# A change to a kernel

A Trainium2 kernel in raw Bass. Each change is traced through the code before it is run; then its result is given, and at the end why.

## The inputs

The reference program's inputs, by name, type and shape:

~~~text
x: float32 [16, 128, 128]
cond_1024: float32 [16, 128]
ctx_768: float32 [16, 128, 96]
L0_xcond_ln1_w: float32 [128]
L0_xcond_ln1_b: float32 [128]
L0_xcond_g1_w: float32 [128, 128]
L0_xcond_g1_b: float32 [128]
L0_xcond_b1_w: float32 [128, 128]
L0_xcond_b1_b: float32 [128]
L0_xcond_ln2_w: float32 [128]
L0_xcond_ln2_b: float32 [128]
L0_xcond_g2_w: float32 [128, 128]
L0_xcond_g2_b: float32 [128]
L0_xcond_b2_w: float32 [128, 128]
L0_xcond_b2_b: float32 [128]
L0_xcond_sa_wq: float32 [128, 1024]
L0_xcond_sa_wkv: float32 [128, 2048]
L0_xcond_sa_wo: float32 [1024, 128]
L0_xcond_sa_bo: float32 [128]
L0_xcond_ca_lnc_w: float32 [96]
L0_xcond_ca_lnc_b: float32 [96]
L0_xcond_ca_wq: float32 [128, 1024]
L0_xcond_ca_wkv: float32 [96, 2048]
L0_xcond_ca_wo: float32 [1024, 128]
L0_xcond_ca_bo: float32 [128]
L0_xcond_ff_w1: float32 [128, 512]
L0_xcond_ff_b1: float32 [512]
L0_xcond_ff_w2: float32 [512, 128]
L0_xcond_ff_b2: float32 [128]
L1_xcond_W_ada: float32 [128, 768]
L1_xcond_b_ada: float32 [768]
L1_xcond_W_qkv: float32 [128, 384]
L1_xcond_b_qkv: float32 [384]
L1_xcond_W_proj: float32 [128, 128]
L1_xcond_b_proj: float32 [128]
L1_xcond_W_ctx: float32 [96, 128]
L1_xcond_b_ctx: float32 [128]
L1_xcond_W_q: float32 [128, 128]
L1_xcond_W_k: float32 [128, 128]
L1_xcond_W_v: float32 [128, 128]
L1_xcond_W_out: float32 [128, 128]
L1_xcond_b_out: float32 [128]
L1_xcond_W_fc1: float32 [128, 512]
L1_xcond_b_fc1: float32 [512]
L1_xcond_W_fc2: float32 [512, 128]
L1_xcond_b_fc2: float32 [128]
L2_xcond_n1_w: float32 [128, 256]
L2_xcond_n1_b: float32 [256]
L2_xcond_n2_w: float32 [128, 256]
L2_xcond_n2_b: float32 [256]
L2_xcond_n3_w: float32 [128, 256]
L2_xcond_n3_b: float32 [256]
L2_xcond_q1: float32 [128, 1024]
L2_xcond_k1: float32 [128, 1024]
L2_xcond_v1: float32 [128, 1024]
L2_xcond_o1_w: float32 [1024, 128]
L2_xcond_o1_b: float32 [128]
L2_xcond_q2: float32 [128, 1024]
L2_xcond_k2: float32 [96, 1024]
L2_xcond_v2: float32 [96, 1024]
L2_xcond_o2_w: float32 [1024, 128]
L2_xcond_o2_b: float32 [128]
L2_xcond_ff_w1: float32 [128, 1024]
L2_xcond_ff_b1: float32 [1024]
L2_xcond_ff_w2: float32 [512, 128]
L2_xcond_ff_b2: float32 [128]
L3_xcond_adaln_w: float32 [1152, 128]
L3_xcond_adaln_b: float32 [1152]
L3_xcond_qn_w: float32 [8]
L3_xcond_qn_b: float32 [8]
L3_xcond_kn_w: float32 [8]
L3_xcond_kn_b: float32 [8]
L3_xcond_ca_in_w: float32 [384, 128]
L3_xcond_ca_in_b: float32 [384]
L3_xcond_ca_out_w: float32 [128, 128]
L3_xcond_ca_out_b: float32 [128]
L3_xcond_cond_w: float32 [128, 96]
L3_xcond_cond_b: float32 [128]
L3_xcond_w1: float32 [512, 128]
L3_xcond_w3: float32 [512, 128]
L3_xcond_w2: float32 [128, 512]
~~~

## The kernel

This version passes the check below. Parts that the changes do not touch are left out, as marked.

~~~python
import concourse.bass as bass
from concourse import mybir
from contextlib import ExitStack
import numpy as np
S, N, D, CD = 16, 128, 128, 96
H, DH, HD = 16, 64, 8
MID = H * DH
PAIRS = S // 2
BANKS, BANK = 8, 512
T4 = 4
KIND = ["rope", "rope", "ff", "small", "small", "ff", "flat", "flat", "ff", "small", "small", "ff"]
CROSS = [False, True, False] * 4
LAST = len(KIND) - 1
EPS = [1e-5] * 3 + [1e-6] * 3 + [1e-5] * 3 + [1e-6] * 3
EPS_CTX = 1e-5
EPS_HEAD = 1e-6
MODPAIR = [0, 0, 1, 2, 3, 4, 5, 6, 7, 8, 9, 10]
NMOD = 11
L3_SELF, L3_CROSS, L3_FF = 9, 10, 11
L2_FF = 8
VEC = {n: i for i, n in enumerate(
    ["ln1_w", "ln1_b", "ln2_w", "ln2_b"]
# ... lines 23 to 25 left out
ROW = {n: i for i, n in enumerate(
    ["o0", "o1", "o2", "o3", "o4", "o5", "o6", "o7", "o8", "o10", "bv1", "bv3", "g0", "g1", "g2"])}
OUT_ROW = ["o0", "o1", "o2", "o3", "o4", "o5", "o6", "o7", "o8", None, "o10", None]
# ... lines 29 to 33 left out
NCONST = _c
RING = 6
HOP = 0.2
TABLE_LOAD = 1.3
LEAD = 7.5
PE, DVE, ACTE, POOL = "TensorE", "VectorE", "ScalarE", "GpSimd"
def steps_of(b, par):
    k = KIND[b]
    out = []
    def add(engine, step, cost, *after):
        out.append(((engine, step, b, par), cost, [a if len(a) == 4 else (*a, b, par) for a in after]))
    add(DVE, "stats", 0.75 if b else 1.5, *([(DVE, "sum", b - 1, par)] if b else []))
    add(POOL, "power", 0.4 if b else 0.8, (DVE, "stats"))
    add(DVE, "norm", 0.3, (POOL, "power"))
    add(PE, "T", 0.15, (DVE, "norm"))
    add(DVE, "T", 0.25, (PE, "T"))
    if k in ("rope", "flat"):
        source = (DVE, "T")
        if k == "rope" and CROSS[b]:
# ... lines 53 to 63 left out
                add(DVE, n, 0.6, (PE, n))
        for i in range(4):
            add(PE, f"VW{i}", 0.9, source, (DVE, "T"))
            add(ACTE, f"VW{i}", 0.55, (PE, f"VW{i}"))
        for i in range(2):
            q = [(ACTE, f"{n}T{i}") if k == "rope" else (DVE, f"{n}{i}") for n in "QK"]
            add(PE, f"S{2 * i}", 1.75, *q)
    elif k == "small":
        if b == L3_SELF:
            add(PE, "HC", 0.25, (DVE, "T"))
            add(DVE, "HC", 0.5, (PE, "HC"))
            add(PE, "VAR", 0.25, (DVE, "HC"))
            add(DVE, "heads", 4.5, (PE, "VAR"))
            add(PE, "G", 0.9, (PE, "T"))
            add(DVE, "G", 0.5, (PE, "G"))
            add(PE, "V", 0.15, (DVE, "T"))
            ready = (DVE, "heads")
        else:
# ... lines 82 to 84 left out
                add(DVE, "C", 0.25, (PE, "C"))
                source = (DVE, "C")
            add(PE, "QK", 0.5, (DVE, "T"), source)
            add(DVE, "QK", 1.2, (PE, "QK"))
            add(PE, "V", 0.25, (DVE, "T"), source)
            ready = (DVE, "QK")
        add(DVE, "V", 0.9, (PE, "V"))
# ... lines 92 to 111 left out
        return out
    for g in range(4):
        s = f"S{g // 2 * 2}" if k != "small" else f"S{g}"
        add(DVE, f"max{g}", 0.65, (PE, s))
        add(ACTE, f"exp{g}", 1.45, (DVE, f"max{g}"))
        add(DVE, f"rcp{g}", 0.12, (ACTE, f"exp{g}"))
        add(POOL, f"prob{g}", 1.05, (DVE, f"rcp{g}"))
        add(PE, f"PT{g}", 0.45, (POOL, f"prob{g}"), *([(PE, ["QT0", "QT1", "KT0", "KT1"][g])] if k == "rope" else []))
        add(DVE, f"PT{g}", 0.65, (PE, f"PT{g}"))
        values = (DVE, "V") if k == "small" else (ACTE, f"VW{g}")
        add(PE, f"MX{g}", 0.45 if k == "small" else 0.9, (DVE, f"PT{g}"), values, *([(PE, f"MX{g - 1}")] if g else []))
    if k == "small":
# ... lines 124 to 129 left out
def units_of(key):
    _, step, b, par = key
    if step[0] == "S" and KIND[b] != "small":
        return [step, f"S{int(step[1]) + 1}"]
    if step[:2] == "MX":
        return ["PV"] if step == "MX0" else []
    return [step]
def unit_read(key):
    engine, step, b, par = key
    if engine in (PE, POOL) or step in ("stats", "norm") or step[:3] in ("max", "rcp"):
        return None
    if step[:3] == "exp":
        return "S" + step[3]
    if step == "heads":
        return "VAR"
    if step == "sum":
        return "D" if KIND[b] == "ff" else "PJ" if KIND[b] == "small" else "PV"
    if engine == ACTE and b == L3_FF:
        return None
    return step
def table_of(key):
    engine, step, b, _ = key
    if engine != ACTE or step[0] not in "eU":
        return None
    return {2: "gelu", 5: "gelu_tanh", 8: "gelu"}.get(b, "exp")
def schedule():
    cost, after, users, way = {}, {}, {}, {}
    for par in range(2):
# ... lines 158 to 163 left out
    def length(key):
        if key not in way:
            way[key] = cost[key] + max([length(u) + HOP for u in users.get(key, [])], default=0)
        return way[key]
# ... lines 168 to 196 left out
        _, key, start, banks = best
        e, _, b, par = key
# ... lines 199 to 214 left out
def is_rope_product(key):
    return key[0] == DVE and KIND[key[2]] == "rope" and key[1] in ("Q0", "Q1", "K0", "K1")
ORDER, BANK_OF = schedule()
UNIT, PER_TURN = {}, [0] * BANKS
# ... lines 219 to 223 left out
SETUP_UNITS = 17
SETUP = [(SETUP_UNITS - b + BANKS - 1) // BANKS for b in range(BANKS)]
def signals_of(engine, step, b):
    if step in ("stats", "power", "norm"):
        return {step: 1 if b else 2}
    if step[:3] in ("max", "rcp"):
        return {step[:3]: 1}
    if engine == POOL:
        return {"prob" if step[0] == "p" else "rotated": 1}
    if engine == DVE and step == "HC":
        return {"squares": 1}
    if step == "heads":
        return {"heads": 1}
    if engine == DVE and step == "V":
        return {"values": 1}
    if engine == ACTE and step == "U0" and b == L3_FF:
        return {"tanh": 1}
    return {}
AT, TOTAL = {}, {}
for _engine in ORDER:
    for _, _step, _b, _par in ORDER[_engine]:
        for _n, _k in signals_of(_engine, _step, _b).items():
            TOTAL[_n] = TOTAL.get(_n, 0) + _k
            AT[_n, _step, _b, _par] = TOTAL[_n]
ROPE = [_key for _key in ORDER[DVE] if is_rope_product(_key)]
DVE_STEPS = 108
WEIGHTS = ["wq0", "wk0", "cq0", "ck0", "f10", "f20",
           "qkv1", "proj1", "ctx1", "cqkv1", "out1", "f11", "f21",
           "wq2", "wk2", "cq2", "ck2", "f12", "f22",
           "gate3", "cond3", "cqkv3", "out3", "f13", "f23"]
LAYER_OF = {n: int(n[-1]) for n in WEIGHTS}
LAYER_COUNT = [sum(l == i for l in LAYER_OF.values()) for i in range(4)]
def tile_of(g, j):
    return DH * (g % 2), T4 * (g // 2) + j
def build(nc, x, ctx, ctx_t, cond_t, vecs, lnc, rows, consts, setup_w, w, out):
    fp32 = mybir.dt.float32
    int32 = mybir.dt.int32
    ALU = mybir.AluOpType
    ACT = mybir.ActivationFunctionType
    AX = mybir.AxisListType.X
    stack = ExitStack()
    with stack:
        def sb(name, *shape):
            return stack.enter_context(nc.sbuf_tensor(name, list(shape), fp32))
        def sem(name):
            return stack.enter_context(nc.semaphore(name))
        W = {n: sb("w_" + n, *a.shape) for n, a in w.items()}
        M = {n: sb("m_" + n, r, H * D) for n, r in (("sa0", D), ("ca0", CD), ("sa2", D), ("ca2", CD))}
        C = sb("consts", 128, NCONST)
        V = sb("vecs", 128, len(VEC))
        LNC = sb("lnc", CD, 2)
        R = sb("rows", 128, len(ROW) * D)
        mod = sb("mod", 128, S, 2 * NMOD)
        condT = sb("condT", 128, S)
        siluT = sb("siluT", 128, S)
# ... lines 279 to 282 left out
        def pair(name, *shape):
            return [sb(f"{name}{p}", *shape) for p in range(2)]
        xin = pair("xin", N, D)
        cin = pair("cin", N, CD)
        ctxT = pair("ctxT", CD, N)
        X = pair("X", N, D)
        xb = pair("xb", N, D)
        gb = pair("gb", N, D)
        xn = pair("xn", N, D)
        cn = pair("cn", N, CD)
        hT = pair("hT", D, N)
        kvT = pair("kvT", D, N)
        modc = pair("modc", 128, 2 * NMOD)
        cb = pair("cb", 128, N)
        gates = pair("gates", N, 3 * D)
        st = pair("st", 128, 2, 6)
        mv = pair("mv", 128, 2, 2)
        ve = pair("ve", 128, 2)
        rstd = pair("rstd", 128, 2)
# ... lines 302 to 307 left out
        VW = pair("VW", N, H * D)
        E = pair("E", N, H, N)
        PT = pair("PT", N, H * N)
# ... lines 311 to 324 left out
        for n, src in setup_w.items():
# ... lines 326 to 334 left out
        ps = stack.enter_context(nc.psum_tensor("ps", [128, BANKS, BANK], fp32))
# ... lines 336 to 340 left out
        x_loaded = [sem(f"x_loaded{p}") for p in range(2)]
# ... lines 342 to 345 left out
        signal = {n: sem(n + "_ready") for n in (
            "stats",
            "power",
            "norm",
            "rotated",
            "max",
# ... lines 352 to 354 left out
            "heads",
            "values",
            "tanh")}
        dve_step = sem("dve_step")
        out_ready = [sem(f"out_ready{p}") for p in range(2)]
        out_done = [sem(f"out_done{p}") for p in range(2)]
        def bank(u, a=0, b=BANK):
            return ps[:, u[0], a:b]
        def c(name):
            return C[:, CONST[name]]
        def v(name):
            return V[:, VEC[name]:VEC[name] + 1]
        def row(name, n=1):
            return R[:, ROW[name] * D:(ROW[name] + n) * D]
        def written(u):
            return SETUP[u[0]] + u[1] + 1
        def vacant(u):
            return SETUP[u[0]] + u[1]
        def latest_first(*units):
            return sorted(units, reverse=True)
        waited = {}
        def fresh(eng, semaphore, count):
            covered = waited.get((eng, semaphore.name), 0) >= count
            if not covered:
                waited[eng, semaphore.name] = count
            return not covered
        block = stack.enter_context(nc.Block())
        @block.sync
        def _(sp):
            def at(dram, i):
                return dram[bass.ds(i, 1)].rearrange("a n d -> (a n) d")
            sp.dma_start(condT[:, :], cond_t).then_inc(small_loaded, 16)
            sp.dma_start(V[:, :], vecs).then_inc(small_loaded, 16)
            sp.dma_start(stage["mod_lin"], setup_w["mod_lin"]).then_inc(setup_loaded["mod"], 16)
            sp.dma_start(stage["mod_silu"], setup_w["mod_silu"]).then_inc(setup_loaded["mod"], 16)
            for n in ("sa0", "ca0", "sa2", "ca2"):
                for k in ("vt_", "wo_"):
                    sp.dma_start(stage[k + n], setup_w[k + n].rearrange("(t p) i -> p t i", t=8))\
                      .then_inc(setup_loaded[n], 16)
                if n == "sa0":
                    sp.dma_start(C[:, :], consts).then_inc(small_loaded, 16)
                    sp.dma_start(LNC[:, :], lnc).then_inc(small_loaded, 16)
                    sp.dma_start(R[:, :], rows.partition_broadcast(128)).then_inc(small_loaded, 16)
                    for p in range(2):
                        sp.dma_start(xin[p][:, :], x[p]).then_inc(x_loaded[p], 16)
                        sp.dma_start(cin[p][:, :], ctx[p]).then_inc(x_loaded[p], 16)
            for n in W:
                sp.dma_start(W[n][:], w[n]).then_inc(layer_loaded[LAYER_OF[n]], 16)
            for p in range(2):
                sp.dma_start(ctxT[p][:, :], ctx_t[p]).then_inc(ctxT_loaded[p], 16)
            with sp.Fori(0, PAIRS - 1) as it:
                read = [sp.snap(it * TOTAL["norm"] + AT["norm", "norm", 0, p]) for p in range(2)]
                stored = sp.snap(it * 16 + 16)
                produced = sp.snap(it + 1)
                this = [it * 2 + p for p in range(2)]
                following = [it * 2 + (2 + p) for p in range(2)]
                for p in range(2):
                    sp.wait_ge(signal["norm"], read[p])
                    sp.dma_start(xin[p][:, :], at(x, following[p])).then_inc(x_loaded[p], 16)
                    sp.dma_start(cin[p][:, :], at(ctx, following[p])).then_inc(x_loaded[p], 16)
                for p in range(2):
                    sp.wait_ge(out_ready[p], produced)
                    sp.dma_start(at(out, this[p]), X[p][:, :]).then_inc(out_done[p], 16)
                for p in range(2):
                    sp.wait_ge(out_done[p], stored)
                    sp.dma_start(ctxT[p][:, :], at(ctx_t, following[p])).then_inc(ctxT_loaded[p], 16)
            for p in range(2):
                sp.wait_ge(out_ready[p], PAIRS)
                sp.dma_start(out[S - 2 + p], X[p][:, :]).then_inc(out_done[p], 16)
            for p in range(2):
                sp.wait_ge(out_done[p], 16 * PAIRS)
        @block.tensor
        def _(pe):
            mm = nc.tensor.matmul
            def set_up():
                pe.wait_ge(small_loaded, 16 * 5)
                pe.wait_ge(setup_loaded["mod"], 32)
                pe.wait_ge(silu_ready, 1)
                lin = silu = 0
                for i in range(22):
                    if i < 4 or 10 <= i < 16:
                        lhs, rhs, lin = stage["mod_lin"][:, lin * D:(lin + 1) * D], condT, lin + 1
                    else:
                        lhs, rhs, silu = stage["mod_silu"][:, silu * D:(silu + 1) * D], siluT, silu + 1
                    last = mm(ps[:, 0, i * S:(i + 1) * S], lhs, rhs[:, :], start=True, stop=True)
                last.then_inc(bank_full[0], 1)
                u = 1
                for n in ("sa0", "ca0", "sa2", "ca2"):
                    pe.wait_ge(setup_loaded[n], 32)
                    rows_ = M[n].shape[0]
                    for g in (0, 2):
                        for i in range(2):
                            if u + i >= BANKS:
                                pe.wait_ge(bank_drained[(u + i) % BANKS], (u + i) // BANKS)
                        for j in range(T4):
                            for i in range(2):
                                p0, t = tile_of(g + i, j)
                                last = mm(ps[0:rows_, (u + i) % BANKS, j * D:(j + 1) * D],
                                          stage["vt_" + n][p0:p0 + DH, t, :], stage["wo_" + n][p0:p0 + DH, t, :],
                                          start=True, stop=True)
                                if j == T4 - 1:
                                    last.then_inc(bank_full[(u + i) % BANKS], 1)
                        u += 2
            def step_of(it, step, b, par):
# ... lines 459 to 463 left out
                    if fresh(pe, bank_drained[unit[0]], vacant(unit)):
                        pe.wait_ge(bank_drained[unit[0]], it * PER_TURN[unit[0]] + vacant(unit))
                if step == "T":
                    count = AT["norm", "norm", b, par] - (1 if b == 0 else 0)
                    if fresh(pe, signal["norm"], count):
                        pe.wait_ge(signal["norm"], it * TOTAL["norm"] + count)
                    nc.tensor.transpose(bank(u, 0, N), xn[par][:, :], c("ident")).then_inc(bank_full[u[0]], 1)
                    if b % 3 == 0 and par == first_par[b]:
                        pe.wait_ge(layer_loaded[b // 3], 16 * LAYER_COUNT[b // 3])
                elif step == "CT":
                    count = AT["norm", "norm", 0, par]
                    if fresh(pe, signal["norm"], count):
                        pe.wait_ge(signal["norm"], it * TOTAL["norm"] + count)
                    nc.tensor.transpose(ps[0:CD, u[0], 0:N], cn[par][:, :], c("ident")).then_inc(bank_full[u[0]], 1)
                elif step == "C":
                    t = UNIT[b - 1, par, "T"]
# ... lines 480 to 484 left out
                elif step == "G":
                    mm(bank(u, 0, 3 * D), cb[par][:, :], W["gate3"][:, :], start=True, stop=True).then_inc(bank_full[u[0]], 1)
                elif step in ("Q0", "Q1", "K0", "K1"):
                    k_of_context = step[0] == "K" and k == "rope" and CROSS[b]
# ... lines 489 to 636 left out
        def _(act):
            def set_up():
                act.wait_ge(small_loaded, 16 * 5)
                nc.scalar.activation(silu_t[:, 0:S], condT[:, :], ACT.Tanh, scale=0.5).then_inc(silu_in, 1)
                u = 1
                for n in ("sa0", "ca0", "sa2", "ca2"):
                    r = M[n].shape[0]
                    for g in range(4):
                        act.wait_ge(bank_full[u % BANKS], u // BANKS + 1)
                        nc.scalar.activation(M[n][:, g * BANK:(g + 1) * BANK], ps[0:r, u % BANKS, :], ACT.Copy)\
                          .then_inc(bank_drained[u % BANKS], 1)
                        u += 1
            def step_of(it, step, b, par):
                if step[:3] == "exp":
                    g = int(step[3])
                    u = UNIT[b, par, f"S{g}"]
                    count = AT["max", f"max{g}", b, par]
                    if fresh(act, signal["max"], count):
                        act.wait_ge(signal["max"], it * TOTAL["max"] + count)
                    for j in range(T4):
                        h = T4 * g + j
                        last = nc.scalar.activation(E[par][:, h, :], bank(u, j * N, (j + 1) * N), ACT.Exp,
                                                    bias=negmax[par][:, h:h + 1],
                                                    accum_out=sums[par][:, h:h + 1])
                    last.then_inc(bank_drained[u[0]], 1)
                    return
                u = UNIT[b, par, step]
                if fresh(act, bank_full[u[0]], written(u)):
                    act.wait_ge(bank_full[u[0]], it * PER_TURN[u[0]] + written(u))
                if step[:2] == "VW":
                    i = int(step[2])
                    nc.scalar.activation(VW[par][:, i * BANK:(i + 1) * BANK], bank(u), ACT.Copy).then_inc(bank_drained[u[0]], 1)
                elif step[:2] in ("QT", "KT"):
                    half = int(step[2])
                    dst = (qT if step[0] == "Q" else kT)[par]
                    nc.scalar.activation(dst[:, T4 * half:T4 * half + T4, :],
                                               bank(u).rearrange("p (t n) -> p t n", t=T4), ACT.Copy).then_inc(bank_drained[u[0]], 1)
                elif b < L2_FF:
                    f, name = (ACT.Gelu, "ff1_0_") if b == 2 else (ACT.Gelu_apprx_tanh, "fc1_")
                    for t in range(T4):
                        last = nc.scalar.activation(hid[par][:, t, :], bank(u, t * N, (t + 1) * N), f,
                                                    bias=v(f"{name}{t}"))
                    last.then_inc(bank_drained[u[0]], 1)
                elif b == L2_FF:
                    for t in range(T4):
                        last = nc.scalar.activation(act_out[par][:, t, :], bank(u, t * N, (t + 1) * N), ACT.Gelu,
                                                    bias=v(f"ff1_2_{T4 + t}"))
                    last.then_inc(bank_drained[u[0]], 1)
                else:
                    nc.scalar.activation(act_out[par], bank(u).rearrange("p (t n) -> p t n", t=T4), ACT.Tanh,
                                         scale=0.5).then_inc(signal["tanh"], 1)
            set_up()
            with act.Fori(0, PAIRS) as it:
                for _, step, b, par in ORDER[ACTE]:
                    step_of(it, step, b, par)
        @block.gpsimd
        def _(pool):
            tt = nc.gpsimd.tensor_tensor
            def step_of(it, step, b, par):
                if step == "power":
                    for k in range(1 if b else 2):
                        count = AT["stats", "stats", b, par] - (0 if b else 1 - k)
                        if fresh(pool, signal["stats"], count):
                            pool.wait_ge(signal["stats"], it * TOTAL["stats"] + count)
                        tt(rstd[par][:, k:k + 1], ve[par][:, k:k + 1], c("neghalf"), ALU.pow)\
                            .then_inc(signal["power"], 1)
                elif step[0] == "R":
                    n = step[1:]
                    m = ROPE.index((DVE, n, b, par))
                    t = UNIT[b, par, n]
                    if fresh(pool, bank_drained[t[0]], written(t)):
                        pool.wait_ge(bank_drained[t[0]], it * PER_TURN[t[0]] + written(t))
                    which, half = "QK".index(n[0]), int(n[1])
                    tt(rot[par][:, which, half * BANK:(half + 1) * BANK],
                       prod[:, m % 2, 0, :], prod[:, m % 2, 1, :], ALU.add).then_inc(signal["rotated"], 1)
                else:
                    g = int(step[4])
                    count = AT["rcp", f"rcp{g}", b, par]
                    if fresh(pool, signal["rcp"], count):
                        pool.wait_ge(signal["rcp"], it * TOTAL["rcp"] + count)
                    e = E[par][:, T4 * g:T4 * g + T4, :]
                    tt(e, e, rinv[par][:, T4 * g:T4 * g + T4].unsqueeze(2).broadcast_to([N, T4, N]),
                       ALU.mult).then_inc(signal["prob"], 1)
            pool.wait_ge(small_loaded, 16 * 5)
            with pool.Fori(0, PAIRS) as it:
                for _, step, b, par in ORDER[POOL]:
                    step_of(it, step, b, par)
        @block.vector
        def _(dve):
            tt, ts = nc.vector.tensor_tensor, nc.vector.tensor_scalar
            steps = [0]
            loop = [None]
            residual = [None, None]
            def step(ins):
                ins.then_inc(dve_step, 1)
                steps[0] += 1
                return steps[0]
            def after(n):
                dve.wait_ge(dve_step, loop[0] * DVE_STEPS + n)
            def set_up():
                n = [0]
                def link(ins):
                    ins.then_inc(setup_step, 1)
                    n[0] += 1
                    dve.wait_ge(setup_step, n[0])
                dve.wait_ge(small_loaded, 16 * 5)
                dve.wait_ge(silu_in, 1)
                link(nc.vector.scalar_tensor_tensor(out=silu_t[:, S:2 * S], in0=silu_t[:, 0:S], scalar=1.0,
                                                    in1=condT[:, :], op0=ALU.add, op1=ALU.mult))
                ts(siluT[:, :], silu_t[:, S:2 * S], 0.5, None, ALU.mult).then_inc(silu_ready, 1)
                link(ts(qn_scaled[:, :], V[:, VEC["qn_w"]:VEC["qn_w"] + 2], float(HD) ** -0.5, None, ALU.mult))
                dve.wait_ge(bank_full[0], 1)
                last = tt(raw[:, :, :], ps[:, 0, 0:22 * S].rearrange("p (i s) -> p i s", s=S),
                          V[:, VEC["raw0"]:VEC["raw0"] + 22].unsqueeze(2).broadcast_to([128, 22, S]), ALU.add)
                last.then_inc(bank_drained[0], 1)
                dve.wait_ge(bank_drained[0], 1)
                for i in range(2):
                    g, s = raw[:, 2 * i, :], raw[:, 2 * i + 1, :]
                    lw, lb = v(f"ln{i + 1}_w"), v(f"ln{i + 1}_b")
                    link(ts(g, g, 1.0, None, ALU.add))
                    ts(mod[:, :, 2 * i], g, lw, None, ALU.mult)
                    link(ts(g, g, lb, None, ALU.mult))
                    link(tt(mod[:, :, 2 * i + 1], g, s, ALU.add))
                for j in range(2, NMOD):
                    scale, shift = (2 * j, 2 * j + 1) if 5 <= j < 8 else (2 * j + 1, 2 * j)
                    ts(mod[:, :, 2 * j], raw[:, scale, :], 1.0, None, ALU.add)
                    last = nc.vector.tensor_copy(mod[:, :, 2 * j + 1], raw[:, shift, :])
                link(last)
            def stats(it, b, par):
                if b == 0:
                    dve.wait_ge(x_loaded[par], it * 32 + 32)
                    nc.vector.tensor_copy(modc[par][:, :],
                                          mod[:, bass.ds(it * 2 + par, 1), :].rearrange("p a m -> p (a m)"))
                    nc.vector.tensor_copy(cb[par][:, :], siluT[:, bass.ds(it * 2 + par, 1)].broadcast_to([128, N]))
                xt = X[par] if b else xin[par]
                todo = [(xt, 0, EPS[b])] + ([(cin[par], 1, EPS_CTX)] if b == 0 else [])
                for src, i, _ in todo:
                    n = step(nc.vector.bn_stats(st[par][:, i, :], src[:, :]))
                after(n)
                if b == L3_CROSS:
                    n = step(tt(gb[par][:, :], gates[par][:, D:2 * D], row(OUT_ROW[b]), ALU.mult))
                elif OUT_ROW[b] is None:
                    n = step(nc.vector.tensor_copy(xb[par][:, :], xt[:, :]))
                else:
                    n = step(tt(xb[par][:, :], xt[:, :], row(OUT_ROW[b]), ALU.add))
                for _, i, _ in todo:
                    m = step(nc.vector.bn_aggr(mv[par][:, i, :], st[par][:, i, :]))
                if b == L3_CROSS:
                    after(n)
                    n = step(tt(xb[par][:, :], xt[:, :], gb[par][:, :], ALU.add))
                residual[par] = n
                after(m)
                for _, i, eps in todo:
                    ts(ve[par][:, i:i + 1], mv[par][:, i, 1:2], eps, None, ALU.add).then_inc(signal["stats"], 1)
            def norm(it, b, par):
                todo = [(X[par] if b else xin[par], xn[par], 0)] + ([(cin[par], cn[par], 1)] if b == 0 else [])
                for src, dst, i in todo:
                    count = AT["power", "power", b, par] - (len(todo) - 1 - i)
                    if fresh(dve, signal["power"], count):
                        dve.wait_ge(signal["power"], it * TOTAL["power"] + count)
                    ts(dst[:, :], src[:, :], mv[par][:, i, 0:1], rstd[par][:, i:i + 1], ALU.subtract, ALU.mult)\
                        .then_inc(signal["norm"], 1)
            def heads(it, b, par):
                u = UNIT[b, par, "VAR"]
                if fresh(dve, bank_full[u[0]], written(u)):
                    dve.wait_ge(bank_full[u[0]], it * PER_TURN[u[0]] + written(u))
                ts(hve[par], bank(u, 0, N), EPS_HEAD, None, ALU.add).then_inc(bank_drained[u[0]], 1)
                if fresh(dve, bank_drained[u[0]], written(u)):
                    dve.wait_ge(bank_drained[u[0]], it * PER_TURN[u[0]] + written(u))
                y, a = hrs[par], hk[par]
                after(step(ts(a.bitcast(int32), hve[par].bitcast(int32), 1, None, ALU.logical_shift_right)))
                after(step(ts(y.bitcast(int32), a.bitcast(int32), -1.0, float(0x5F3759DF), ALU.mult, ALU.add)))
                for _ in range(3):
                    after(step(tt(a, y, y, ALU.mult)))
                    after(step(nc.vector.scalar_tensor_tensor(out=a, in0=a, scalar=-0.5, in1=hve[par],
                                                              op0=ALU.mult, op1=ALU.mult)))
                    after(step(nc.vector.scalar_tensor_tensor(out=y, in0=a, scalar=1.5, in1=y,
                                                              op0=ALU.add, op1=ALU.mult)))
                after(step(tt(hz[par], hc[par], y, ALU.mult)))
                ts(qT[par][:, 0, :], hz[par], qn_scaled[:, 0:1], qn_scaled[:, 1:2], ALU.mult, ALU.add)
                after(step(ts(hk[par], hz[par], v("kn_w"), v("kn_b"), ALU.mult, ALU.add)))
                for j in range(T4):
                    last = ts(kT[par][:, j, :], hk[par], c("rowmask")[:, j:j + 1], None, ALU.mult)
                last.then_inc(signal["heads"], 1)
            def residual_sum(it, b, par):
                k = KIND[b]
                u = UNIT[b, par, "D" if k == "ff" else "PJ" if k == "small" else "PV"]
                if fresh(dve, bank_full[u[0]], written(u)):
                    dve.wait_ge(bank_full[u[0]], it * PER_TURN[u[0]] + written(u))
                after(residual[par])
                if b == 0:
                    dve.wait_ge(ctxT_loaded[par], it * 16 + 16)
                if b < L3_SELF:
                    tt(X[par][:, :], bank(u, 0, D), xb[par][:, :], ALU.add).then_inc(bank_drained[u[0]], 1)
                    if fresh(dve, bank_drained[u[0]], written(u)):
                        dve.wait_ge(bank_drained[u[0]], it * PER_TURN[u[0]] + written(u))
                else:
                    i = b - L3_SELF
                    nc.vector.scalar_tensor_tensor(
                        out=res[par], in0=bank(u, 0, D), scalar=0.5 if b == L3_FF else 1.0,
                        in1=gates[par][:, i * D:(i + 1) * D], op0=ALU.mult, op1=ALU.mult).then_inc(bank_drained[u[0]], 1)
                    if fresh(dve, bank_drained[u[0]], written(u)):
                        dve.wait_ge(bank_drained[u[0]], it * PER_TURN[u[0]] + written(u))
# ... lines 840 to 842 left out
                    else:
                        after(step(ins))
            def read(it, n, b, par):
                k = KIND[b]
                u = UNIT[b, par, n]
# ... lines 848 to 907 left out
                elif n == "HC":
                    nc.vector.tensor_copy(hc[par], bank(u, 0, N)).then_inc(bank_drained[u[0]], 1)
                    if fresh(dve, bank_drained[u[0]], written(u)):
                        dve.wait_ge(bank_drained[u[0]], it * PER_TURN[u[0]] + written(u))
                    tt(hsq[par], hc[par], hc[par], ALU.mult).then_inc(signal["squares"], 1)
                elif n[:2] == "PT":
                    g = int(n[2])
                    nc.vector.tensor_copy(PT[par][:, g * BANK:(g + 1) * BANK], bank(u)).then_inc(bank_drained[u[0]], 1)
                elif n == "PV":
                    nc.vector.tensor_copy(outT[par][:, :], bank(u, 0, N)).then_inc(bank_drained[u[0]], 1)
                elif b == L2_FF:
                    t = UNIT[b, par, "U1"]
# ... lines 920 to 926 left out
                elif n == "U0":
                    nc.vector.scalar_tensor_tensor(
                        out=mid[par].rearrange("p t n -> p (t n)"), in0=act_out[par].rearrange("p t n -> p (t n)"),
                        scalar=1.0, in1=bank(u), op0=ALU.add, op1=ALU.mult).then_inc(bank_drained[u[0]], 1)
                else:
                    t = UNIT[b, par, "U0"]
                    if fresh(dve, bank_drained[t[0]], written(t)):
                        dve.wait_ge(bank_drained[t[0]], it * PER_TURN[t[0]] + written(t))
                    tt(hid[par].rearrange("p t n -> p (t n)"), mid[par].rearrange("p t n -> p (t n)"), bank(u),
                             ALU.mult).then_inc(bank_drained[u[0]], 1)
            def step_of(it, name, b, par):
                if name == "stats":
                    stats(it, b, par)
                elif name == "norm":
                    norm(it, b, par)
                elif name == "heads":
                    heads(it, b, par)
                elif name == "sum":
                    residual_sum(it, b, par)
                elif name[:3] == "max":
                    g = int(name[3])
                    u = UNIT[b, par, f"S{g}"]
                    if fresh(dve, bank_full[u[0]], written(u)):
                        dve.wait_ge(bank_full[u[0]], it * PER_TURN[u[0]] + written(u))
                    nc.vector.tensor_reduce(negmax[par][:, T4 * g:T4 * g + T4],
                                            bank(u).rearrange("p (h m) -> p h m", h=T4), AX, ALU.max,
                                            negate=True).then_inc(signal["max"], 1)
                elif name[:3] == "rcp":
                    g = int(name[3])
                    t = UNIT[b, par, f"S{g}"]
                    if fresh(dve, bank_drained[t[0]], written(t)):
                        dve.wait_ge(bank_drained[t[0]], it * PER_TURN[t[0]] + written(t))
                    hs = slice(T4 * g, T4 * g + T4)
                    nc.vector.reciprocal(rinv[par][:, hs], sums[par][:, hs]).then_inc(signal["rcp"], 1)
                else:
                    read(it, name, b, par)
            set_up()
            with dve.Fori(0, PAIRS) as it:
                loop[0] = it
                for _, name, b, par in ORDER[DVE]:
                    step_of(it, name, b, par)
            assert steps[0] == DVE_STEPS, steps[0]
def constants():
    t = np.zeros((128, NCONST), np.float32)
    p = np.arange(128)
    t[:, CONST["ident"]] = np.eye(128)
    mean8 = (p[:, None] // HD == p[None, :] // HD) / HD
    t[:, CONST["mean8"]] = mean8
    t[:, CONST["center"]] = np.eye(128) - mean8
    member = (p[:, None] // HD) % T4 == np.arange(T4)[None, :]
    t[:, CONST["rowmask"]] = member
    t[:, CONST["colmask"]] = member.T.reshape(1, -1)
    inv = (1.0 / np.float32(10000.0) ** (np.arange(0, DH, 2, dtype=np.float32) / np.float32(DH))).astype(np.float32)
    ang = np.arange(N, dtype=np.float32)[:, None] * inv[None, :]
    cos = np.repeat(np.cos(ang), 2, axis=1)
    sin = np.stack([-np.sin(ang), np.sin(ang)], axis=-1).reshape(N, DH)
    scale = float(DH) ** -0.5
    t[:, CONST["cosk"]], t[:, CONST["sink"]] = cos, sin
    t[:, CONST["cosq"]], t[:, CONST["sinq"]] = cos * scale, sin * scale
    t[:, CONST["neghalf"]] = -0.5
    return t
def laid_out(a):
# ... lines 989 to 993 left out
    t16 = lambda v: np.tile(v, H)
# ... lines 995 to 1025 left out
def kernel(**inputs):
# ... lines 1027 to 1031 left out
    def declare(group, prefix):
        aps = {}
        for name, a in group.items():
            a = np.ascontiguousarray(a)
            arrays[prefix + name] = a
            aps[name] = nc.dram_tensor(prefix + name, a.shape, mybir.dt.from_np(a.dtype), kind="ExternalInput").ap()
        return aps
    m, s, r = declare(main, "in_"), declare(setup_w, "set_"), declare({n: w[n] for n in WEIGHTS}, "res_")
    out = nc.dram_tensor("out_x", (S, N, D), mybir.dt.float32, kind="ExternalOutput").ap()
# ... lines 1041 to 1043 left out
~~~

## The check

Each version is built for the chip and then run in the instruction-level simulator with its race detector on. The run must end, and the outputs must be finite and agree with the reference within bounds. A version can fail by a data race, a semaphore race, a deadlock, NaN or inf, wrong values, a read of memory that it has not written, or a refusal by the build. The simulator fills memory that was never written with NaN and refuses most reads of bytes that still belong to an earlier tile. The race detector takes semaphore waits and drains, with what follows from them, as order. Queue order serves between TensorE's matmuls and transposes, except in the row-tile case below; on another engine it does not order a compute instruction's write after an earlier compute instruction's read, whatever the distance. It also counts as data races, when nothing orders them, two engines on one PSUM bank and 32-partition quadrant, reads included; two matmuls from different row tiles of one tiling mode into one bank and quadrant; and two Pool instructions in which different Q7 cores both read or both write the same 16 partitions, the cores being counted from each operand's start partition. A wait on an engine's compute instruction covers its earlier compute instructions. Most reads of SBUF or PSUM bytes last written under another tensor's name are refused, padding included.

## Change 1, to the kernel above

~~~diff
--- before.py
+++ after.py
@@ -42,11 +42,13 @@
     out = []
     def add(engine, step, cost, *after):
         out.append(((engine, step, b, par), cost, [a if len(a) == 4 else (*a, b, par) for a in after]))
-    add(DVE, "stats", 0.75 if b else 1.5, *([(DVE, "sum", b - 1, par)] if b else []))
-    add(POOL, "power", 0.4 if b else 0.8, (DVE, "stats"))
-    add(DVE, "norm", 0.3, (POOL, "power"))
-    add(PE, "T", 0.15, (DVE, "norm"))
-    add(DVE, "T", 0.25, (PE, "T"))
+    add(DVE, "stats", 0.85 if b else 1.4, (DVE, "sum", b - 1 if b else LAST, par))
+    add(POOL, "power", 0.5 if b else 1.0, (DVE, "stats"))
+    add(DVE, "norm", 0.3 if b else 0.6, (POOL, "power"))
+    if b == 0:
+        add(DVE, "mods", 0.2)
+    add(PE, "T", 0.12, *([(DVE, "norm")] if b else []))
+    add(DVE, "T", 0.32, (PE, "T"), *([] if b else [(DVE, "mods")]))
     if k in ("rope", "flat"):
         source = (DVE, "T")
         if k == "rope" and CROSS[b]:
@@ -64,16 +66,16 @@
                 add(DVE, n, 0.6, (PE, n))
         for i in range(4):
             add(PE, f"VW{i}", 0.9, source, (DVE, "T"))
-            add(ACTE, f"VW{i}", 0.55, (PE, f"VW{i}"))
+            add(ACTE, f"VW{i}", 0.5, (PE, f"VW{i}"))
         for i in range(2):
             q = [(ACTE, f"{n}T{i}") if k == "rope" else (DVE, f"{n}{i}") for n in "QK"]
             add(PE, f"S{2 * i}", 1.75, *q)
     elif k == "small":
         if b == L3_SELF:
             add(PE, "HC", 0.25, (DVE, "T"))
-            add(DVE, "HC", 0.5, (PE, "HC"))
+            add(DVE, "HC", 0.55, (PE, "HC"))
             add(PE, "VAR", 0.25, (DVE, "HC"))
-            add(DVE, "heads", 4.5, (PE, "VAR"))
+            add(DVE, "heads", 5.5, (PE, "VAR"))
             add(PE, "G", 0.9, (PE, "T"))
             add(DVE, "G", 0.5, (PE, "G"))
             add(PE, "V", 0.15, (DVE, "T"))
@@ -85,7 +87,7 @@
                 add(DVE, "C", 0.25, (PE, "C"))
                 source = (DVE, "C")
             add(PE, "QK", 0.5, (DVE, "T"), source)
-            add(DVE, "QK", 1.2, (PE, "QK"))
+            add(DVE, "QK", 1.4, (PE, "QK"))
             add(PE, "V", 0.25, (DVE, "T"), source)
             ready = (DVE, "QK")
         add(DVE, "V", 0.9, (PE, "V"))
@@ -112,12 +114,12 @@
         return out
     for g in range(4):
         s = f"S{g // 2 * 2}" if k != "small" else f"S{g}"
-        add(DVE, f"max{g}", 0.65, (PE, s))
-        add(ACTE, f"exp{g}", 1.45, (DVE, f"max{g}"))
+        add(DVE, f"max{g}", 0.6, (PE, s))
+        add(ACTE, f"exp{g}", 1.4, (DVE, f"max{g}"))
         add(DVE, f"rcp{g}", 0.12, (ACTE, f"exp{g}"))
-        add(POOL, f"prob{g}", 1.05, (DVE, f"rcp{g}"))
+        add(POOL, f"prob{g}", 1.0, (DVE, f"rcp{g}"))
         add(PE, f"PT{g}", 0.45, (POOL, f"prob{g}"), *([(PE, ["QT0", "QT1", "KT0", "KT1"][g])] if k == "rope" else []))
-        add(DVE, f"PT{g}", 0.65, (PE, f"PT{g}"))
+        add(DVE, f"PT{g}", 0.6, (PE, f"PT{g}"))
         values = (DVE, "V") if k == "small" else (ACTE, f"VW{g}")
         add(PE, f"MX{g}", 0.45 if k == "small" else 0.9, (DVE, f"PT{g}"), values, *([(PE, f"MX{g - 1}")] if g else []))
     if k == "small":
@@ -136,7 +138,7 @@
     return [step]
 def unit_read(key):
     engine, step, b, par = key
-    if engine in (PE, POOL) or step in ("stats", "norm") or step[:3] in ("max", "rcp"):
+    if engine in (PE, POOL) or step in ("stats", "norm", "mods") or step[:3] in ("max", "rcp"):
         return None
     if step[:3] == "exp":
         return "S" + step[3]
@@ -225,7 +227,9 @@
 SETUP = [(SETUP_UNITS - b + BANKS - 1) // BANKS for b in range(BANKS)]
 def signals_of(engine, step, b):
     if step in ("stats", "power", "norm"):
-        return {step: 1 if b else 2}
+        return {step: 1} if b else {}
+    if step == "mods":
+        return {}
     if step[:3] in ("max", "rcp"):
         return {step[:3]: 1}
     if engine == POOL:
@@ -355,6 +359,7 @@
             "heads",
             "values",
             "tanh")}
+        first = {n: [sem(f"first_{n}{p}") for p in range(2)] for n in ("stats", "power", "norm")}
         dve_step = sem("dve_step")
         out_ready = [sem(f"out_ready{p}") for p in range(2)]
         out_done = [sem(f"out_done{p}") for p in range(2)]
@@ -403,13 +408,13 @@
             for p in range(2):
                 sp.dma_start(ctxT[p][:, :], ctx_t[p]).then_inc(ctxT_loaded[p], 16)
             with sp.Fori(0, PAIRS - 1) as it:
-                read = [sp.snap(it * TOTAL["norm"] + AT["norm", "norm", 0, p]) for p in range(2)]
+                normed = sp.snap(it * 2 + 2)
                 stored = sp.snap(it * 16 + 16)
                 produced = sp.snap(it + 1)
                 this = [it * 2 + p for p in range(2)]
                 following = [it * 2 + (2 + p) for p in range(2)]
                 for p in range(2):
-                    sp.wait_ge(signal["norm"], read[p])
+                    sp.wait_ge(first["norm"][p], normed)
                     sp.dma_start(xin[p][:, :], at(x, following[p])).then_inc(x_loaded[p], 16)
                     sp.dma_start(cin[p][:, :], at(ctx, following[p])).then_inc(x_loaded[p], 16)
                 for p in range(2):
@@ -418,6 +423,10 @@
                 for p in range(2):
                     sp.wait_ge(out_done[p], stored)
                     sp.dma_start(ctxT[p][:, :], at(ctx_t, following[p])).then_inc(ctxT_loaded[p], 16)
+            for p in range(2):
+                sp.wait_ge(first["norm"][p], 2 * PAIRS)
+                sp.dma_start(xin[p][:, :], x[p]).then_inc(x_loaded[p], 16)
+                sp.dma_start(cin[p][:, :], ctx[p]).then_inc(x_loaded[p], 16)
             for p in range(2):
                 sp.wait_ge(out_ready[p], PAIRS)
                 sp.dma_start(out[S - 2 + p], X[p][:, :]).then_inc(out_done[p], 16)
@@ -464,16 +473,15 @@
                     if fresh(pe, bank_drained[unit[0]], vacant(unit)):
                         pe.wait_ge(bank_drained[unit[0]], it * PER_TURN[unit[0]] + vacant(unit))
                 if step == "T":
-                    count = AT["norm", "norm", b, par] - (1 if b == 0 else 0)
-                    if fresh(pe, signal["norm"], count):
-                        pe.wait_ge(signal["norm"], it * TOTAL["norm"] + count)
+                    if b == 0:
+                        pe.wait_ge(first["norm"][par], it * 2 + 1)
+                    elif fresh(pe, signal["norm"], AT["norm", "norm", b, par]):
+                        pe.wait_ge(signal["norm"], it * TOTAL["norm"] + AT["norm", "norm", b, par])
                     nc.tensor.transpose(bank(u, 0, N), xn[par][:, :], c("ident")).then_inc(bank_full[u[0]], 1)
                     if b % 3 == 0 and par == first_par[b]:
                         pe.wait_ge(layer_loaded[b // 3], 16 * LAYER_COUNT[b // 3])
                 elif step == "CT":
-                    count = AT["norm", "norm", 0, par]
-                    if fresh(pe, signal["norm"], count):
-                        pe.wait_ge(signal["norm"], it * TOTAL["norm"] + count)
+                    pe.wait_ge(first["norm"][par], it * 2 + 2)
                     nc.tensor.transpose(ps[0:CD, u[0], 0:N], cn[par][:, :], c("ident")).then_inc(bank_full[u[0]], 1)
                 elif step == "C":
                     t = UNIT[b - 1, par, "T"]
@@ -692,14 +700,18 @@
         @block.gpsimd
         def _(pool):
             tt = nc.gpsimd.tensor_tensor
+            def first_power(turn, par):
+                for k in range(2):
+                    pool.wait_ge(first["stats"][par], turn * 2 + (k + 1))
+                    tt(rstd[par][:, k:k + 1], ve[par][:, k:k + 1], c("neghalf"), ALU.pow)\
+                        .then_inc(first["power"][par], 1)
             def step_of(it, step, b, par):
-                if step == "power":
-                    for k in range(1 if b else 2):
-                        count = AT["stats", "stats", b, par] - (0 if b else 1 - k)
-                        if fresh(pool, signal["stats"], count):
-                            pool.wait_ge(signal["stats"], it * TOTAL["stats"] + count)
-                        tt(rstd[par][:, k:k + 1], ve[par][:, k:k + 1], c("neghalf"), ALU.pow)\
-                            .then_inc(signal["power"], 1)
+                if step == "power" and b == 0:
+                    first_power(it + 1, par)
+                elif step == "power":
+                    if fresh(pool, signal["stats"], AT["stats", "stats", b, par]):
+                        pool.wait_ge(signal["stats"], it * TOTAL["stats"] + AT["stats", "stats", b, par])
+                    tt(rstd[par][:, 0:1], ve[par][:, 0:1], c("neghalf"), ALU.pow).then_inc(signal["power"], 1)
                 elif step[0] == "R":
                     n = step[1:]
                     m = ROPE.index((DVE, n, b, par))
@@ -718,6 +730,8 @@
                     tt(e, e, rinv[par][:, T4 * g:T4 * g + T4].unsqueeze(2).broadcast_to([N, T4, N]),
                        ALU.mult).then_inc(signal["prob"], 1)
             pool.wait_ge(small_loaded, 16 * 5)
+            for par in range(2):
+                first_power(0, par)
             with pool.Fori(0, PAIRS) as it:
                 for _, step, b, par in ORDER[POOL]:
                     step_of(it, step, b, par)
@@ -725,8 +739,7 @@
         def _(dve):
             tt, ts = nc.vector.tensor_tensor, nc.vector.tensor_scalar
             steps = [0]
-            loop = [None]
-            residual = [None, None]
+            loop = [0]
             def step(ins):
                 ins.then_inc(dve_step, 1)
                 steps[0] += 1
@@ -762,40 +775,46 @@
                     ts(mod[:, :, 2 * j], raw[:, scale, :], 1.0, None, ALU.add)
                     last = nc.vector.tensor_copy(mod[:, :, 2 * j + 1], raw[:, shift, :])
                 link(last)
+            def mods(it, par):
+                nc.vector.tensor_copy(modc[par][:, :],
+                                      mod[:, bass.ds(it * 2 + par, 1), :].rearrange("p a m -> p (a m)"))
+                nc.vector.tensor_copy(cb[par][:, :], siluT[:, bass.ds(it * 2 + par, 1)].broadcast_to([128, N]))
+            def first_stats(turn, par):
+                dve.wait_ge(x_loaded[par], turn * 32 + 32)
+                for i, src in enumerate((xin, cin)):
+                    n = step(nc.vector.bn_stats(st[par][:, i, :], src[par][:, :]))
+                after(n)
+                step(tt(xb[par][:, :], xin[par][:, :], row(OUT_ROW[0]), ALU.add))
+                for i in range(2):
+                    n = step(nc.vector.bn_aggr(mv[par][:, i, :], st[par][:, i, :]))
+                after(n)
+                for i, eps in enumerate((EPS[0], EPS_CTX)):
+                    ts(ve[par][:, i:i + 1], mv[par][:, i, 1:2], eps, None, ALU.add).then_inc(first["stats"][par], 1)
+            def first_norm(turn, par):
+                for i, (src, dst) in enumerate(((xin, xn), (cin, cn))):
+                    dve.wait_ge(first["power"][par], turn * 2 + (i + 1))
+                    ts(dst[par][:, :], src[par][:, :], mv[par][:, i, 0:1], rstd[par][:, i:i + 1],
+                       ALU.subtract, ALU.mult).then_inc(first["norm"][par], 1)
             def stats(it, b, par):
-                if b == 0:
-                    dve.wait_ge(x_loaded[par], it * 32 + 32)
-                    nc.vector.tensor_copy(modc[par][:, :],
-                                          mod[:, bass.ds(it * 2 + par, 1), :].rearrange("p a m -> p (a m)"))
-                    nc.vector.tensor_copy(cb[par][:, :], siluT[:, bass.ds(it * 2 + par, 1)].broadcast_to([128, N]))
-                xt = X[par] if b else xin[par]
-                todo = [(xt, 0, EPS[b])] + ([(cin[par], 1, EPS_CTX)] if b == 0 else [])
-                for src, i, _ in todo:
-                    n = step(nc.vector.bn_stats(st[par][:, i, :], src[:, :]))
+                xt = X[par]
+                after(step(nc.vector.bn_stats(st[par][:, 0, :], xt[:, :])))
+                if b == L3_CROSS:
+                    gated = step(tt(gb[par][:, :], gates[par][:, D:2 * D], row(OUT_ROW[b]), ALU.mult))
+                elif OUT_ROW[b] is None:
+                    step(nc.vector.tensor_copy(xb[par][:, :], xt[:, :]))
+                else:
+                    step(tt(xb[par][:, :], xt[:, :], row(OUT_ROW[b]), ALU.add))
+                n = step(nc.vector.bn_aggr(mv[par][:, 0, :], st[par][:, 0, :]))
+                if b == L3_CROSS:
+                    after(gated)
+                    n = step(tt(xb[par][:, :], xt[:, :], gb[par][:, :], ALU.add))
                 after(n)
-                if b == L3_CROSS:
-                    n = step(tt(gb[par][:, :], gates[par][:, D:2 * D], row(OUT_ROW[b]), ALU.mult))
-                elif OUT_ROW[b] is None:
-                    n = step(nc.vector.tensor_copy(xb[par][:, :], xt[:, :]))
-                else:
-                    n = step(tt(xb[par][:, :], xt[:, :], row(OUT_ROW[b]), ALU.add))
-                for _, i, _ in todo:
-                    m = step(nc.vector.bn_aggr(mv[par][:, i, :], st[par][:, i, :]))
-                if b == L3_CROSS:
-                    after(n)
-                    n = step(tt(xb[par][:, :], xt[:, :], gb[par][:, :], ALU.add))
-                residual[par] = n
-                after(m)
-                for _, i, eps in todo:
-                    ts(ve[par][:, i:i + 1], mv[par][:, i, 1:2], eps, None, ALU.add).then_inc(signal["stats"], 1)
+                ts(ve[par][:, 0:1], mv[par][:, 0, 1:2], EPS[b], None, ALU.add).then_inc(signal["stats"], 1)
             def norm(it, b, par):
-                todo = [(X[par] if b else xin[par], xn[par], 0)] + ([(cin[par], cn[par], 1)] if b == 0 else [])
-                for src, dst, i in todo:
-                    count = AT["power", "power", b, par] - (len(todo) - 1 - i)
-                    if fresh(dve, signal["power"], count):
-                        dve.wait_ge(signal["power"], it * TOTAL["power"] + count)
-                    ts(dst[:, :], src[:, :], mv[par][:, i, 0:1], rstd[par][:, i:i + 1], ALU.subtract, ALU.mult)\
-                        .then_inc(signal["norm"], 1)
+                if fresh(dve, signal["power"], AT["power", "power", b, par]):
+                    dve.wait_ge(signal["power"], it * TOTAL["power"] + AT["power", "power", b, par])
+                ts(xn[par][:, :], X[par][:, :], mv[par][:, 0, 0:1], rstd[par][:, 0:1], ALU.subtract, ALU.mult)\
+                    .then_inc(signal["norm"], 1)
             def heads(it, b, par):
                 u = UNIT[b, par, "VAR"]
                 if fresh(dve, bank_full[u[0]], written(u)):
@@ -823,7 +842,6 @@
                 u = UNIT[b, par, "D" if k == "ff" else "PJ" if k == "small" else "PV"]
                 if fresh(dve, bank_full[u[0]], written(u)):
                     dve.wait_ge(bank_full[u[0]], it * PER_TURN[u[0]] + written(u))
-                after(residual[par])
                 if b == 0:
                     dve.wait_ge(ctxT_loaded[par], it * 16 + 16)
                 if b < L3_SELF:
@@ -935,10 +953,16 @@
                     tt(hid[par].rearrange("p t n -> p (t n)"), mid[par].rearrange("p t n -> p (t n)"), bank(u),
                              ALU.mult).then_inc(bank_drained[u[0]], 1)
             def step_of(it, name, b, par):
-                if name == "stats":
+                if name == "stats" and b == 0:
+                    first_stats(it + 1, par)
+                elif name == "stats":
                     stats(it, b, par)
+                elif name == "norm" and b == 0:
+                    first_norm(it + 1, par)
                 elif name == "norm":
                     norm(it, b, par)
+                elif name == "mods":
+                    mods(it, par)
                 elif name == "heads":
                     heads(it, b, par)
                 elif name == "sum":
@@ -961,11 +985,15 @@
                 else:
                     read(it, name, b, par)
             set_up()
+            for par in range(2):
+                first_stats(0, par)
+                first_norm(0, par)
+            before_loop = steps[0]
             with dve.Fori(0, PAIRS) as it:
                 loop[0] = it
                 for _, name, b, par in ORDER[DVE]:
                     step_of(it, name, b, par)
-            assert steps[0] == DVE_STEPS, steps[0]
+            assert steps[0] - before_loop == DVE_STEPS, steps[0] - before_loop
 def constants():
     t = np.zeros((128, NCONST), np.float32)
     p = np.arange(128)
~~~

### Trace

1. Hunks in order.
 - `steps_of` head: costs; `stats` of b=0 now follows `(DVE, "sum", LAST, par)`; new step `mods`; PE `T` of b=0 loses its `norm` dependency; DVE `T` of b=0 follows `mods`.
 - Next three hunks: costs only.
 - `unit_read`, `signals_of`: `mods` has no bank and no signal; block 0 leaves the shared `stats`, `power`, `norm` counts.
 - Semaphores `first[...]`: six new.
 - SP: waits on `first["norm"][p]`; one extra reload of `xin`, `cin` after the loop.
 - PE: `T` of b=0 and `CT` wait on `first["norm"]`.
 - Pool: `first_power` before the loop and at `it + 1`.
 - DVE: `loop = [0]`, `residual` removed; `mods`, `first_stats`, `first_norm` added; `stats` and `norm` rewritten; `after(residual[par])` removed; a prologue added; assert offset by `before_loop`.

2. Counts of `dve_step`. `first_stats` makes 2 bn_stats + 1 add + 2 bn_aggr = 5 steps, so the prologue makes 10. Inside the loop block 0 again makes 5 per parity, block 10 makes 4 (bn_stats, gb, aggr, xb), and the others 3, as before the change. The body therefore keeps 108. The first body step has n = 11 at trip 0 and its target at trip `it` is `it*108 + 11`; the true count is 10 + 108·it + 1. These agree on trips 0, 3 and 7. In the prologue `loop[0]` is 0, so the targets are 1 to 10.

3. Can SP and DVE starve each other over `x_loaded`? The first load gives 32. SP trip `it` waits for `first["norm"] >= 2*it+2`, met by turn `it`, then adds 32. DVE at trip `it` wants `(it+1)*32+32`: 64 at trip 0, 160 at trip 3, 288 at trip 7. Supply is 32 + 7·32 + 32 = 288, the last 32 from the added post-loop loads, which wait for 16 and stand before the `out_ready` wait. Turn 7's norm is made in trip 6, so 16 is reached. In each trip SP also issues its loads before waiting on `out_ready`. There is no cycle here.

4. Does the reload overwrite `xin` or `cin` under a reader? The readers are bn_stats, the xb add and both norms, all DVE instructions at or before the second `first["norm"]` increment. That increment covers them.

5. Pool handshake. The two `ve` writes bring `first["stats"]` to 2t+1 and 2t+2; Pool waits for `turn*2+(k+1)` and DVE then for `turn*2+(i+1)` on power. Turn 0 uses 1, 2; turn 3 uses 7, 8; turn 8 uses 17, 18. `rstd` is overwritten only after a DVE increment later than block 11's norm. `ve` is overwritten after block 11's wait on power. Both directions are ordered.

6. Does `first_stats(it+1)` overwrite `xb` while the last sum still reads it? The last sum's closing lines are left out, but `after(n)` following the two bn_stats waits on a later DVE instruction and so covers every earlier one. The `xb` write comes after it. `st` was last read by block 11's bn_aggr, behind `after(n)`. `mv` is written after the same wait. `xn` and `cn` had PE readers whose banks this parity's drains waited for much earlier. Nothing in the hoisted code writes `X`, so its store is not disturbed.

7. Removed `after(residual[par])`. It ordered the `xb` write before the read in the sum. In the new `stats` the final `after(n)` names the bn_aggr, issued after `xb`, or in block 10 the `xb` add itself. `first_stats` ends likewise. The removed wait is redundant.

8. PE `T` of b=0 waits for `it*2+1`: 1, 7 and 15 at trips 0, 3 and 7, supplied by the prologue or the previous trip. `CT` waits one higher. Counts hold. Part of `schedule` and the hidden dependency of `CT` are left out, so whether a cycle arises in `length` cannot be settled from the page.

9. Added block `mods`: `tensor_copy(modc[par], mod[...])`, then `tensor_copy(cb[par], siluT[...])`, neither with an increment. Formerly both stood in `stats` of b=0, before bn_stats and `after(n)`, and that wait covered them. Which wait covers them now? `cb` is read by PE `G` in block 9, and the norm waits of that turn follow later DVE instructions, so `cb` is ordered.

10. `modc` is a DVE product whose visible purpose is per-block scale and shift, and the new dependency `(DVE, "T")` on `(DVE, "mods")` states that DVE `T` of b=0 reads it. The body of `read` for `T` is left out; the reader is inferred from that dependency and from `MODPAIR[0] = 0`. For a bank reader the printed pattern is a wait on `bank_full`, raised by PE `T`.

11. Does that wait reach back to `mods`? At trip 0 PE `T` waits for `first["norm"][0] >= 1`, raised in the prologue, and for the bank's vacancy, raised in set-up. At trip 3 it waits for 7, raised at the end of trip 2. Neither follows this trip's `mods`. PE can fill the bank before DVE has issued the copy, and DVE then passes the wait while the copy is in flight. `mods` contains no `step`, `after` or other wait.

12. Could another DVE step between `mods` and `T` supply a wait? Parity 0's other DVE work of block 0 hangs on `T`, and the other parity also starts with `mods` and `T`. The order from `schedule` is unseen, but nothing printed forces a covering wait between the two. Does the intervening `cb` copy suffice? The Trainium skill (VectorE: DVE Perf Modes) says a statistic used by the next op as a per-partition scalar was read stale, and that a semaphore or one intervening op removed it in measurement. The check, however, takes waits and drains as order. The kernel itself waits with `after(gated)` although a bn_aggr lies between.

13. Values: if the bytes land, `modc` holds the right column `it*2+par` (0, 6, 14 for parity 0), and `mod` is complete after the last `link`. So the numbers would probably be right in issue order.

14. Weighing. The semaphore totals, the reload of inputs, the Pool handshake and the lost residual wait all close. The open place is `modc`: its copy was moved off the path that carried `after(n)` and the norm-to-PE chain, and DVE `T` of block 0 reads it behind a wait tied only to the previous trip. The forecast is a data race on `modc`, met in the first trip. The doubt lies in the left-out lines of `read` and in how strictly a write followed by a read on one engine is treated; a scheduling cycle through the hidden `CT` line ranks behind.

Verdict before the run: it fails with a data race (chance of passing: 33 in 100).

### Result

The version failed with a data race.

~~~text
RaceCondition: Single-core race (core 0)
READ(modc0) without proper synchronization with prior op WRITE(modc0) which is DVE instruction #49, but this READ is only synchronized with DVE instructions through #46.
Prior Instruction I-3462 : DVE TensorCopy out=[dt.float32@modc0_set:[[22, 128], [1, 22]]] in=[dt.float32@mod_set:R[DVE_tmp_3469][[352, 128], [1, 22]]] 
Current Instruction I-3495 : DVE TensorScalarPtr wait:S[bank_full0]>=R[DVE_tmp_3492] out=[dt.float32@hT0_set:[[128, 128], [1, 128]]] in=[dt.float32@ps_set:[[4096, 128], [1, 128]], dt.float32@modc0_set:[[22, 128], [1, 1]], dt.float32@modc0_set+1:[[22, 128], [1, 1]]] op0=AluOpType.mult reverse0=False op1=AluOpType.add reverse1=False apply_transpose=False is_tensor_scalar_addr=False is_scalar_tensor_tensor=False is_tensor_tensor_scan=False negate_second_output=False  update:S[bank_drained0]++1
~~~

## Trying a fix

Step 11 found it: `modc0`'s copy is DVE instruction #49, its reader waits only on `bank_full0`, and known order stops at #46. `mods` needs a completion wait of its own; counting the later `cb` copy covers both copies, and `DVE_STEPS` grows by two.

~~~diff
--- before.py
+++ after.py
@@ -251,5 +251,5 @@
             AT[_n, _step, _b, _par] = TOTAL[_n]
 ROPE = [_key for _key in ORDER[DVE] if is_rope_product(_key)]
-DVE_STEPS = 108
+DVE_STEPS = 110
 WEIGHTS = ["wq0", "wk0", "cq0", "ck0", "f10", "f20",
            "qkv1", "proj1", "ctx1", "cqkv1", "out1", "f11", "f21",
@@ -779,5 +779,5 @@
                 nc.vector.tensor_copy(modc[par][:, :],
                                       mod[:, bass.ds(it * 2 + par, 1), :].rearrange("p a m -> p (a m)"))
-                nc.vector.tensor_copy(cb[par][:, :], siluT[:, bass.ds(it * 2 + par, 1)].broadcast_to([128, N]))
+                after(step(nc.vector.tensor_copy(cb[par][:, :], siluT[:, bass.ds(it * 2 + par, 1)].broadcast_to([128, N]))))
             def first_stats(turn, par):
                 dve.wait_ge(x_loaded[par], turn * 32 + 32)
~~~

Each `mods` now waits for its `cb` copy, which also covers the `modc` copy before it, in both parities. The body makes 108 + 2 = 110 steps; with the prologue's 10, targets still match the count on every trip. The wait needs only earlier DVE work, so no cycle arises. The risk left is a second race behind the first, in left-out lines; the printed handshakes for `xin`, `xb`, `rstd` and `ve` close. Chance of passing: 88 in 100.

The patched version passed the check.

The run confirms the `cb` copy's completion wait and the total of 110; it found no second race, and nothing ran on a chip. This is a real wait on each parity's copies, so it cures the fault. It orders slightly more than `T` needs, since the `cb` copy is awaited too. The rest of the change stays.

## Why change 1 failed

The deciding rule comes from the message and the check: a DVE read of what an earlier DVE instruction wrote needs a wait or a drain that covers the write; queue order alone does not serve there. In the passing kernel the two copies stood in `stats` before bn_stats and its `after(n)`, which covered them.

On a chip the harm is unclear: by the skill page cited in step 12, one intervening DVE op removed the stale read in measurement.

The trace in hindsight. Step 11 decided it: PE's wait on `first["norm"]` is met by work issued before this trip's `mods`, so `bank_full` does not cover the copy. Step 10 inferred the reader from `(DVE, "mods")`, since the `T` lines of `read` are left out; the message settles it. Step 11's words on bank vacancy "raised in set-up" and step 12's on the DVE order rest on left-out lines of `schedule` and `step_of`; the message settles that no covering wait stood between, and that the checker is strict here. The `CT` scheduling doubt of steps 8 and 14 is settled too: the kernel was built and ran to this read. The patched version's pass bears out the counts and handshakes of steps 2 to 8 under the check.

To carry over. When a change parts a write from the instructions whose completion wait used to cover it, check which wait covers that write now. A cross-engine wait that can be met before the write is issued cannot cover it.
